# A change to a kernel

A Trainium2 kernel in raw Bass. Each change is traced through the code before it is run; then its result is given, and at the end why.

## The inputs

From the reference program:

~~~python
kernel_name = 'mk_flamingo_gated_d1_seqx_r2_9e9e82'
~~~

The reference program's inputs, by name, type and shape:

~~~text
x: float32 [32, 256, 512]
ctx_1024: float32 [32, 256, 512]
g_xattn: float32 [1]
g_ffn: float32 [1]
L0_xattn_w_q: float32 [512, 512]
L0_xattn_b_q: float32 [512]
L0_xattn_w_k: float32 [512, 512]
L0_xattn_b_k: float32 [512]
L0_xattn_w_v: float32 [512, 512]
L0_xattn_b_v: float32 [512]
L0_xattn_w_o: float32 [512, 512]
L0_xattn_b_o: float32 [512]
L0_ffn_weight: float32 [512, 512]
L0_ffn_bias: float32 [512]
~~~

## The kernel

This version passes the check below. Parts that the changes do not touch are left out, as marked.

~~~python
from contextlib import ExitStack
import concourse.bass as bass
from concourse import mybir
F32 = mybir.dt.float32
F32R = mybir.dt.float32r
BF16 = mybir.dt.bfloat16
F8 = mybir.dt.float8e4
ALU = mybir.AluOpType
ACT = mybir.ActivationFunctionType
AX = mybir.AxisListType
P = 128
HEADS = 16
# ... lines 13 to 18 left out
TIE = 2.0 ** -20
SLOTS = HEADS
# ... lines 21 to 33 stand in the diff
ADD_SLOT = 14
WSCALE_SLOT = 8
ROUND_SLOT = 11
# ... lines 37 to 44 stand in the diff
    T = S // P
    KC = D // P
    DK = D // HEADS
    NB = D // FP6_BLOCK
    SCALE = -float(DK) ** -0.5
    STEPS = B + STAGES - 1
# ... lines 51 to 62 stand in the diff
        return not isinstance(n, int) or n > 0
    with ExitStack() as es:
        def sb(name, shape, dt=F32):
            return es.enter_context(nc.sbuf_tensor(name, shape, dt))
        def pb(name):
            return es.enter_context(nc.psum_tensor(name, [P, 512], F32))
        def sem(name):
            return es.enter_context(nc.semaphore(name))
# ... lines 71 to 76 left out
        gate = sb("gate", [P, 2])
        bias_q = sb("bias_q", [P, KC])
        bias_k = sb("bias_k", [P, KC])
# ... lines 80 to 86 stand in the diff
        aT_lo = sb("aT_lo", [P, KC, S], F32R)
        cT_hi = sb("cT_hi", [P, KC, S], F32R)
        cT_lo = sb("cT_lo", [P, KC, S], F32R)
        q_hi = sb("q_hi", [P, 2, S], F32R)
        q_lo = sb("q_lo", [P, 2, S], F32R)
        k_hi = sb("k_hi", [P, 2, S], F32R)
        k_lo = sb("k_lo", [P, 2, S], F32R)
# ... lines 94 to 100 stand in the diff
        den = sb("den", [P, 2, T, HEADS])
# ... lines 102 to 109 stand in the diff
        var1 = sb("var1", [P, T])
        rstd1 = sb("rstd1", [P, T])
        stats2 = sb("stats2", [P, T, 6])
        mom2 = sb("mom2", [P, T, 2])
        var2 = sb("var2", [P, T])
        rstd2 = sb("rstd2", [P, T])
        amax = sb("amax", [P, T * NB])
        blk = sb("blk", [P, T * NB])
        blk_inv = sb("blk_inv", [P, T * NB])
        blk_up = sb("blk_up", [P, T * NB])
        free = all_probs[:, :, :].rearrange("p h k -> p (h k)")
# ... lines 121 to 140 stand in the diff
        whi_ok = sem("whi_ok")
        wlo_ok = sem("wlo_ok")
# ... lines 143 to 147 left out
        bv_lo_ok = sem("bv_lo_ok")
        addo_done = sem("addo_done")
# ... lines 150 to 156 stand in the diff
        va1 = sem("va1")
        rs1 = sem("rs1")
        xn_ok = sem("xn_ok")
        xb_ok = sem("xb_ok")
        st2, mo2, va2, rs2 = sem("st2"), sem("mo2"), sem("va2"), sem("rs2")
        done = {k: sem(f"{k}_done") for k in ("xT", "cT", "dT", "q", "k", "v", "o", "f")}
        hi_ok = {k: sem(f"{k}_hi_ok") for k in ("xT", "cT", "dT", "q", "k", "oT")}
        left = {k: sem(f"{k}_left") for k in ("xT", "cT", "dT", "q", "k", "v", "o", "f")}
        s_done = sem("s_done")
        max_ok = sem("max_ok")
# ... lines 167 to 170 left out
        pT_even = sem("pT_even")
        pT_odd = sem("pT_odd")
        av_done = sem("av_done")
        olo_ok = sem("olo_ok")
# ... lines 175 to 181 left out
        xf_ok = sem("xf_ok")
        def batch_of(t, b):
            return t[bass.ds(b, 1), :, :].rearrange("o (t p) d -> p (o t) d", p=P)
# ... lines 185 to 189 left out
            return b.rearrange("(c p) -> p c", p=P)
        def across(b):
            return b.partition_broadcast(P)
        def for_steps(step):
            for i in range(STEPS):
                step(i, i % X_RING)
        def weight_chunks(i, slot):
            for n, w in enumerate(WEIGHTS):
                for c, its_slot in enumerate(WEIGHT_SLOTS[w][1]):
                    if at(i, WEIGHT_SLOTS[w][0]) and slot == its_slot:
                        yield KC * n + c, w, c
        def place(ph, lag):
            return (ph - lag) % X_RING
        def side(ph, lag):
            return (ph - lag) % 2
# ... lines 205 to 224 stand in the diff
            def load_weight(w):
                for n, arrived in enumerate(raw_in[w]):
                    cols = slice(n * D // 2, (n + 1) * D // 2)
                    sp.dma_start(raw[w][:, :, cols],
                                 w_dram[w][:, cols].rearrange("(c p) d -> p c d", p=P)).then_inc(arrived, 16)
            def load_first():
                load_weight("k")
                load_weight("q")
                for t, src in ((gates[:, 0:1], g_xattn), (gates[:, 1:2], g_ffn)):
                    sp.dma_start(t, across(src)).then_inc(small_in, 16)
# ... lines 235 to 243 stand in the diff
                sp.wait_ge(wT_done, KC * (WEIGHTS.index("q") + 1))
                load_weight("o")
            def stack(kind, b, pair):
                dst, sources = (q_stack, (q_hi, q_lo, q_hi)) if kind == "q" else (k_stack, (k_hi, k_hi, k_lo))
                for j in range(GROUP):
                    for r, src in enumerate(sources):
                        h = 2 * GROUP * pair + j
                        sp.dma_start(dst[r * DK:(r + 1) * DK, h:h + GROUP + 1:GROUP, :].bitcast(F32),
                                     src[j * DK:(j + 1) * DK, :, :].bitcast(F32)).then_inc(
                                         stacked[kind][pair][j // 2], 16)
            def step(i, ph):
                if live(i - 2):
# ... lines 256 to 263 stand in the diff
                    sp.dma_start(cs[:, :, :], batch_of(ctx_in, i)).then_inc(c_in, 16)
                if at(i, 0):
                    load_first()
                if at(i, 1):
                    load_last()
                if live(i - 2):
# ... lines 270 to 278 stand in the diff
                        sp.wait_ge(max_ok, HEADS * (b - 1) + HEADS // 2)
                    else:
                        sp.wait_ge(left["k"], 2 * b + 1)
                    stack("k", b, 0)
# ... lines 283 to 290 stand in the diff
            nc.gpsimd.memset(causal[:, :], 0.0).then_inc(consts, 1)
            nc.gpsimd.memset(minus_half[:, :], -0.5).then_inc(consts, 1)
# ... lines 293 to 297 left out
            def divide(b, h, sd):
                pool.wait_ge(rden_ok, HEADS * b + h + 1)
                for t, cols in enumerate((slice(0, P), slice(P, 3 * P))):
                    p = probs[:, h % P_RING, cols]
# ... lines 302 to 325 stand in the diff
                    nc.gpsimd.tensor_tensor(blocks(wf_rows), blocks(wf_rows), wide(wblk_inv, FP6_BLOCK),
                                            ALU.mult).then_inc(wz_ok, 1)
                    pool.wait_ge(w8_ok, 1)
                    nc.gpsimd.tensor_tensor(blocks(wf_rows), blocks(w8_rows), wide(wblk_up, FP6_BLOCK),
                                            ALU.mult).then_inc(wd_ok, 1)
                for s in range(SLOTS):
                    lag, h = (2, s - 1) if s else (3, SLOTS - 1)
                    if live(i - lag):
                        divide(i - lag, h, side(ph, lag))
                    b = i - 1
                    if at(i, 1) and s == XB_SLOTS[0]:
                        pool.wait_ge(add_ok, 2)
                    if s in XB_SLOTS and live(b):
                        pool.wait_ge(xn_ok, 2 * b + 2)
                        xb = xs[:, place(ph, 1), XB_SLOTS.index(s), :]
                        nc.gpsimd.tensor_tensor(xb, xb, add_o[:, :], ALU.add).then_inc(xb_ok, 1)
                    if s == LN1_SLOT + 1 and live(i):
# ... lines 343 to 351 stand in the diff
            pe.wait_ge(ident_ok, 1)
            def three(out, a_hi, a_lo, b_hi, b_lo, chunks=range(KC)):
                for c in chunks:
                    nc.tensor.matmul(out, a_hi(c), b_hi(c), start=c == 0, stop=False)
# ... lines 356 to 361 stand in the diff
                elif w != "f" and c % 2 == 0:
                    pe.wait_ge(raw_in[w][c // 2], 16)
                if u >= len(weight_ps):
                    pe.wait_ge(wlo_ok, u - len(weight_ps) + 1)
                for m in range(KC):
                    last = nc.tensor.transpose(weight_ps[u % len(weight_ps)][:, m * P:(m + 1) * P],
                                               raw[w][:, m, c * P:(c + 1) * P], ident[:, :])
                last.then_inc(wT_done, 1)
# ... lines 370 to 376 stand in the diff
                bank = s_ps[h % 2]
                if h % 8 in (0, 2):
                    pe.wait_ge(stacked["q"][h // 8][h % 8 // 2], STACK_DMAS * 16 * (b + 1))
                    pe.wait_ge(stacked["k"][h // 8][h % 8 // 2], STACK_DMAS * 16 * (b + 1))
                if some(n - 1):
                    pe.wait_ge(max_ok, n - 1)
# ... lines 383 to 385 left out
            def transpose_probs(b, h):
                pe.wait_ge(div_ok, HEADS * b + h + 1)
                if some(n := 8 * b + h // 2):
                    pe.wait_ge(pT_odd if h % 2 else pT_even, n)
                for m in range(3):
# ... lines 391 to 415 stand in the diff
                if kind in ("xT", "cT", "dT"):
                    src = {"xT": xn, "cT": cs, "dT": yz}[kind]
                    if kind == "xT":
                        pe.wait_ge(xn_ok, 2 * b + half + 1)
# ... lines 420 to 423 left out
                    for c in range(KC):
                        last = nc.tensor.transpose(bank[:, c * P:(c + 1) * P], src[:, half, c * P:(c + 1) * P],
                                                   ident[:, :])
                elif kind in ("q", "k"):
# ... lines 428 to 432 left out
                    last = three(bank[:, m * S:(m + 1) * S],
# ... lines 434 to 436 left out
                else:
                    hi, lo, src = {"v": (cT_hi, cT_lo, "cT"), "o": (oT_hi, oT_lo, None),
                                   "f": (aT_hi, aT_lo, "dT")}[kind]
                    if part == 0 and kind == "o":
                        pe.wait_ge(olo_ok, 2 * b + 2)
                    elif part == 0:
                        pe.wait_ge(left[src], 2 * b + half + 1)
                    last = three(bank[:, :], lambda c: hi[:, c, tok], lambda c: lo[:, c, tok],
# ... lines 445 to 455 stand in the diff
                    pe.wait_ge(add_ok, 1)
# ... lines 457 to 470 stand in the diff
                        bias_through_o()
            for_steps(step)
        @block.scalar
        def _(act):
            def weight_hi(u, w, c):
                act.wait_ge(wT_done, u + 1)
                nc.scalar.activation(w_hi[w][:, c, :], weight_ps[u % len(weight_ps)][:, :], ACT.Copy,
                                     scale=weight_scale[w]).then_inc(whi_ok, 1)
            def gates_and_biases():
                act.wait_ge(small_in, 16 * 5)
                nc.scalar.activation(gate[:, :], gates[:, :], ACT.Tanh).then_inc(gate_ok, 1)
                nc.scalar.activation(bias_q[:, :], bias_q[:, :], ACT.Copy, scale=SCALE).then_inc(gate_ok, 1)
                nc.scalar.activation(oT_hi[:, :, 0:P], wide(bias_v[:, :], P), ACT.Copy).then_inc(bv_hi_ok, 1)
                act.wait_ge(gate_ok, 2)
            def exponentials(b, h, sd):
                n = HEADS * b + h
                act.wait_ge(max_ok, n + 1)
                for t, cols in enumerate((slice(0, P), slice(P, 3 * P))):
                    last = nc.scalar.activation(probs[:, h % P_RING, cols], probs[:, h % P_RING, cols], ACT.Exp,
# ... lines 490 to 504 stand in the diff
                            act.wait_ge(stacked[kind][1 - half][e], STACK_DMAS * 16 * n)
                    dst, bias = (q_hi, bias_q) if kind == "q" else (k_hi, bias_k)
                    for m in range(2):
                        last = nc.scalar.activation(dst[:, m, :], bank[:, m * S:(m + 1) * S], ACT.Identity,
                                                    bias=bias[:, 2 * half + m:2 * half + m + 1])
                    last.then_inc(hi_ok[kind], 1)
                else:
                    dst = cT_hi if kind == "cT" else aT_hi
                    if kind == "cT":
                        if some(n := 2 * b):
                            act.wait_ge(done["k"], n)
                            act.wait_ge(done["v"], n)
                    elif kind == "xT":
                        if some(n := 2 * (b - 3) + half + 1):
                            act.wait_ge(done["f"], n)
                    else:
                        act.wait_ge(done["q"], 2 * (min(b + 2, B - 1) if isinstance(b, int) else b + 2) + 2)
                    nc.scalar.activation(dst[:, :, half * P:(half + 1) * P],
                                         bank[:, :].rearrange("p (c k) -> p c k", c=KC),
                                         ACT.Copy).then_inc(hi_ok[kind], 1)
            def to_grid(b, t):
                act.wait_ge(gate_ok, 2)
                act.wait_ge(z_ok[t], b + 1)
                nc.scalar.activation(y8[:, t, :], yz[:, t, :], ACT.Copy, scale=GRID, bias=-TIE * GRID,
                                     saturate=False).then_inc(y8_ok[t], 1)
            def output_hi(b, r):
# ... lines 531 to 555 stand in the diff
                    if at(i, 1) and s == BIAS_SLOT:
                        gates_and_biases()
                    if at(i, 1) and s == ROUND_SLOT:
# ... lines 559 to 567 stand in the diff
            def weight_lo(u, w, c):
                dve.wait_ge(whi_ok, u + 1)
                nc.vector.scalar_tensor_tensor(w_lo[w][:, c, :], weight_ps[u % len(weight_ps)][:, :], weight_scale[w],
# ... lines 571 to 577 stand in the diff
                dve.wait_ge(wscale_ok, 1)
                nc.vector.tensor_scalar(wblk, wmax, 1.0 / FP6_MAX, SCALE_MIN, ALU.mult,
# ... lines 580 to 582 left out
                nc.vector.tensor_scalar(wblk_up, wblk, 1.0 / GRID, None, ALU.mult).then_inc(wscale_ok, 1)
# ... lines 584 to 590 stand in the diff
                dve.wait_ge(bv_hi_ok, 1)
                nc.vector.tensor_tensor(oT_lo[:, :, 0:P], wide(bias_v[:, :], P), oT_hi[:, :, 0:P].bitcast(F32),
                                        ALU.subtract).then_inc(bv_lo_ok, 1)
                dve.wait_ge(gate_ok, 2)
            def maxima(b, h, sd):
# ... lines 596 to 601 left out
                for t, cols in enumerate((slice(0, P), slice(P, 3 * P))):
                    last = nc.vector.tensor_tensor_reduce(
# ... lines 604 to 606 left out
            def moments(n, tiles, src, stats, mom, var, st, mo, va):
                for t in tiles:
                    last = nc.vector.bn_stats(stats[:, t, :], src[:, t, :])
                last.then_inc(st, 1)
                dve.wait_ge(ident_ok, 2)
                dve.wait_ge(st, n)
                for t in tiles:
                    last = nc.vector.bn_aggr(mom[:, t, :], stats[:, t, :])
                last.then_inc(mo, 1)
# ... lines 616 to 623 stand in the diff
                    for m in range(2):
                        last = nc.vector.scalar_tensor_tensor(
                            lo[:, m, :], bank[:, m * S:(m + 1) * S], bias[:, 2 * half + m:2 * half + m + 1],
                            hi[:, m, :].bitcast(F32), ALU.add, ALU.subtract)
                    last.then_inc(left[kind], 1)
# ... lines 629 to 644 stand in the diff
                    tok = slice(half * P, (half + 1) * P)
                    nc.vector.tensor_tensor(lo[:, :, tok], bank[:, :].rearrange("p (c k) -> p c k", c=KC),
                                            hi[:, :, tok].bitcast(F32), ALU.subtract).then_inc(left[kind], 1)
            def reciprocals(b, h, sd):
                dve.wait_ge(p_ok, HEADS * b + h + 1)
# ... lines 650 to 669 stand in the diff
                                        ALU.max).then_inc(blk_ok, 1)
                dve.wait_ge(blk_ok, 2 * b + t + 1)
# ... lines 672 to 677 stand in the diff
                        maxima(i - 2, s, side(ph, 2))
# ... lines 679 to 701 stand in the diff
                        bias_v_lo()
                    if at(i, 1) and s == WSCALE_SLOT:
                        weight_scales()
                    if at(i, 1) and s == ADD_SLOT + 1:
                        added()
# ... lines 707 to 719 stand in the diff
def kernel(**inputs):
# ... lines 721 to 726 left out
    for name in _INS:
        a = _np.ascontiguousarray(inputs[name])
        arrays[f"in_{name}"] = a
        args.append(nc.dram_tensor(f"in_{name}", a.shape, _mybir.dt.from_np(a.dtype), kind="ExternalInput").ap())
# ... lines 731 to 734 left out
~~~

## The check

Each version is built for the chip and then run in the instruction-level simulator with its race detector on. The run must end, and the outputs must be finite and agree with the reference within bounds. A version can fail by a data race, a semaphore race, a deadlock, NaN or inf, wrong values, a read of memory that it has not written, or a refusal by the build. The simulator fills memory that was never written with NaN and refuses most reads of bytes that still belong to an earlier tile.

## Change 1, to the kernel above

~~~diff
--- before.py
+++ after.py
@@ -21,13 +21,14 @@
 GROUP = 4
 PT_LAG = 3
 AV_HEADS = 2 * GROUP
-AV_LAG = 11
-OUT_SLOTS = ((AV_LAG + 1) % SLOTS, (AV_LAG + AV_HEADS + 1) % SLOTS)
+AV_SLOT = 3
+AV_STEPS = 3
 UNITS = [("cT", 0, 1), ("cT", 1, 1), ("q", 1, 2), ("dT", 0, 4), ("k", 0, 1), ("dT", 1, 4), ("f", 0, 4), ("xT", 0, 1),
          ("f", 1, 4), ("xT", 1, 1), ("o", 0, 3), ("o", 1, 3), ("q", 0, 1), ("v", 0, 1), ("k", 1, 1), ("v", 1, 1)]
-BANKS = (0, 1, 2, 0, 1, 2, 0, 1, 2, 0, 1, 2, 0, 1, 0, 2)
+LAST_O = ((1, ("dT", 0)), (4, ("dT", 1)), (4, ("o", 0)), (5, ("o", 1)), (9, ("f", 0)), (10, ("f", 1)))
+BANKS = 4
 PARTS = {"cT": 1, "xT": 1, "dT": 1, "q": 4, "k": 4, "v": 4, "o": 4, "f": 4}
-SLOT_PARTS = (2, 4, 4, 1, 1, 5, 4, 2, 3, 4, 4, 1, 3, 3, 3, 2)
+SLOT_PARTS = (2, 4, 4, 0, 2, 5, 4, 2, 3, 4, 3, 3, 3, 3, 2, 2)
 WEIGHT_SLOTS = {"k": (1, (0, 0, 0, 0)), "q": (1, (0, 0, 0, 0)), "v": (1, (6, 9, 9, 9)), "o": (1, (10, 12, 12, 13)),
                 "f": (1, (13, 14, 14, 14))}
 BIAS_SLOT = 1
@@ -37,8 +38,8 @@
 STAGES = 5
 XB_SLOTS = (9, 12)
 LN1_SLOT = 6
-XN_SLOT = SLOTS - 1
-X_RING = 4
+XN_SLOTS = (2, 3)
+X_RING = 5
 P_RING = 4
 def fused_kernel(nc, x, ctx_in, g_xattn, g_ffn, w_q, b_q, w_k, b_k, w_v, b_v, w_o, b_o, w_f, b_f, out):
     B, S, D = x.shape
@@ -51,12 +52,32 @@
     WEIGHTS = "kqvof"
     w_dram = dict(zip(WEIGHTS, (w_k, w_q, w_v, w_o, w_f)))
     STACK_DMAS = 3 * GROUP // 2
-    assert T == 2 and GROUP * DK == P and KC * GROUP == HEADS and len(UNITS) == len(BANKS)
-    parts = [(u, part) for u, (kind, _, _) in enumerate(UNITS) for part in range(PARTS[kind])]
-    slot_of = [s for s in range(SLOTS) for _ in range(SLOT_PARTS[s])]
-    assert len(parts) == len(slot_of)
+    assert T == 2 and GROUP * DK == P and KC * GROUP == HEADS
     def live(b):
         return not isinstance(b, int) or 0 <= b < B
+    usual = [(u, part) for u, (kind, _, _) in enumerate(UNITS) for part in range(PARTS[kind])]
+    slot_of = [s for s in range(SLOTS) for _ in range(SLOT_PARTS[s])]
+    assert len(usual) == len(slot_of)
+    lag_of = {(kind, half): lag for kind, half, lag in UNITS}
+    work = {}
+    for i in range(STEPS):
+        if i == B + 2:
+            for s, (kind, half) in LAST_O:
+                work.setdefault((i, s), []).extend((kind, half, i - lag_of[kind, half], p) for p in range(PARTS[kind]))
+        else:
+            for (u, part), s in zip(usual, slot_of):
+                kind, half, lag = UNITS[u]
+                if live(i - lag):
+                    work.setdefault((i, s), []).append((kind, half, i - lag, part))
+    taken = []
+    for i in range(STEPS):
+        for s in range(SLOTS):
+            if s == AV_SLOT and live(i - AV_STEPS):
+                taken += [("av", r, i - AV_STEPS) for r in range(2)]
+            taken += [(kind, half, b) for kind, half, b, part in work.get((i, s), ()) if part == 0]
+            if (i, s) == (1, ADD_SLOT):
+                taken.append(("bias", 0, 0))
+    place_of = {who: n for n, who in enumerate(taken)}
     def at(i, n):
         return isinstance(i, int) and i == n
     def some(n):
@@ -80,7 +101,8 @@
         bias_v = sb("bias_v", [P, KC])
         add_o = sb("add_o", [P, D])
         add_f = sb("add_f", [P, D])
-        xs = sb("xs", [P, X_RING, T, D])
+        xs_yz = sb("xs_yz", [P, X_RING + 1, T, D])
+        xs, yz = xs_yz[:, :X_RING], xs_yz[:, X_RING]
         cs = sb("cs", [P, T, D])
         xn = sb("xn", [P, T, D])
         aT_hi = sb("aT_hi", [P, KC, S], F32R)
@@ -94,7 +116,7 @@
         q_stack = sb("q_stack", [3 * DK, HEADS, S], F32R)
         k_stack = sb("k_stack", [3 * DK, HEADS, S], F32R)
         vs = sb("vs", [P, 2, T, D])
-        all_probs = sb("all_probs", [P, P_RING + AV_HEADS, 3 * P])
+        all_probs = sb("all_probs", [P, P_RING + HEADS, 3 * P])
         probs = all_probs[:, :P_RING, :]
         probsT = all_probs[:, P_RING:, :]
         neg_max = sb("neg_max", [P, 2, T, HEADS])
@@ -102,8 +124,6 @@
         rden = sb("rden", [P, 2, T, HEADS])
         oT_hi = sb("oT_hi", [P, KC, S], F32R)
         oT_lo = sb("oT_lo", [P, KC, S], F32R)
-        x1 = sb("x1", [P, 2, T, D])
-        yz = sb("yz", [P, T, D])
         y8 = sb("y8", [P, T, D], F8)
         stats1 = sb("stats1", [P, T, 6])
         mom1 = sb("mom1", [P, T, 2])
@@ -121,20 +141,19 @@
         x_places = xs[:, 2:4].rearrange("p r t d -> p (r t) d")
         raw = {"k": vs[:, :, :, :].rearrange("p n t d -> p (n t) d"), "q": x_places,
                "v": free[:, :KC * D].rearrange("p (c d) -> p c d", c=KC),
-               "o": x_places, "f": x1[:, :, :, :].rearrange("p n t d -> p (n t) d")}
+               "o": x_places, "f": xs_yz[:, X_RING - 1:].rearrange("p r t d -> p (r t) d")}
         wf_rows = raw["f"].rearrange("p c d -> p (c d)")
         w8_rows = free[:, KC * D:KC * D + KC * D // 4].bitcast(F8)
         wmax, wblk, wblk_inv, wblk_up = (free[:, KC * D + KC * D // 4 + n * KC * NB:][:, :KC * NB] for n in range(4))
         weight_scale = {"q": SCALE, "k": 1.0, "v": 1.0, "o": gate[:, 0:1], "f": gate[:, 1:2]}
-        proj = [pb(f"proj{n}") for n in range(max(BANKS) + 1)]
+        proj = [pb(f"proj{n}") for n in range(BANKS)]
         s_ps = [pb(f"s_ps{n}") for n in range(2)]
         pT_ps = [pb(f"pT_ps{n}") for n in range(2)]
-        oT_ps = pb("oT_ps")
         weight_ps = s_ps + pT_ps
         consts = sem("consts")
         ident_ok = sem("ident_ok")
         small_in = sem("small_in")
-        raw_in = {w: [sem(f"raw_{w}_in{n}") for n in range(2)] for w in WEIGHTS if w != "f"}
+        raw_in = {w: [sem(f"raw_{w}_in{n}") for n in range(2)] for w in WEIGHTS}
         added_in = sem("added_in")
         gate_ok = sem("gate_ok")
         wT_done = sem("wT_done")
@@ -150,7 +169,7 @@
         add_ok = sem("add_ok")
         x_in = sem("x_in")
         c_in = sem("c_in")
-        x1_moved = [sem(f"x1_moved{n}") for n in range(2)]
+        out_moved = sem("out_moved")
         stacked = {k: [[sem(f"{k}_stacked{n}_{e}") for e in range(2)] for n in range(2)] for k in "qk"}
         st1 = sem("st1")
         mo1 = sem("mo1")
@@ -205,20 +224,16 @@
         def transposed_head(i, s):
             lag = 2 if s >= PT_LAG else 3
             return lag, i - lag, (s - PT_LAG) % SLOTS
-        def finished(slot, ago=1):
-            for (u, part), at_slot in zip(parts, slot_of):
-                kind, half, lag = UNITS[u]
-                if at_slot == (slot - ago) % SLOTS and part == PARTS[kind] - 1:
-                    yield u, kind, half, lag + (slot < ago)
-        def bank_before(u, i):
-            bank = BANKS[u]
-            while True:
-                u, i = (u - 1, i) if u else (len(UNITS) - 1, i - 1)
-                if isinstance(i, int) and i < 0:
-                    return None
-                kind, half, lag = UNITS[u]
-                if BANKS[u] == bank and live(i - lag):
-                    return kind, 2 * (i - lag) + half + 1
+        def finished(i, s, ago=1):
+            n = SLOTS * i + s - ago
+            for kind, half, b, part in work.get((n // SLOTS, n % SLOTS), ()):
+                if part == PARTS[kind] - 1:
+                    yield kind, half, b
+        def bank_of(kind, half, b):
+            return proj[place_of[kind, half, b] % BANKS]
+        def bank_before(kind, half, b):
+            n = place_of[kind, half, b] - BANKS
+            return taken[n] if n >= 0 else None
         block = es.enter_context(nc.Block())
         @block.sync
         def _(sp):
@@ -235,9 +250,9 @@
                 for t, src in ((bias_q, b_q), (bias_k, b_k), (bias_v, b_v)):
                     sp.dma_start(t[:, :], column(src), allow_slow_non_contiguous=True).then_inc(small_in, 16)
             def load_last():
-                for n, arrived in enumerate(x1_moved):
-                    sp.dma_start(x1[:, n, :, :], w_f[n * S:(n + 1) * S, :].rearrange("(c p) d -> p c d", p=P)).then_inc(
-                        arrived, 16)
+                for n, arrived in enumerate(raw_in["f"]):
+                    sp.dma_start(raw["f"][:, 2 * n:2 * n + 2, :],
+                                 w_f[n * S:(n + 1) * S, :].rearrange("(c p) d -> p c d", p=P)).then_inc(arrived, 16)
                 load_weight("v")
                 for t, src in ((add_o, b_o), (add_f, b_f)):
                     sp.dma_start(t[:, :], across(src)).then_inc(added_in, 16)
@@ -256,8 +271,12 @@
                     sp.wait_ge(left["k"], 2 * (i - 2) + 2)
                     stack("k", i - 2, 1)
                 if live(i):
-                    if some(n := 2 * i):
-                        sp.wait_ge(xn_ok, n)
+                    if i == 1:
+                        sp.wait_ge(xn_ok, 2)
+                    elif 1 < i < X_RING:
+                        sp.wait_ge(wT_done, KC * len(WEIGHTS))
+                    elif i >= X_RING:
+                        sp.wait_ge(out_moved, 16 * T * (i - X_RING + 1))
                     sp.dma_start(xs[:, place(ph, 0), :, :], batch_of(x, i)).then_inc(x_in, 16)
                     if some(n := 2 * i):
                         sp.wait_ge(done["cT"], n)
@@ -270,9 +289,10 @@
                     sp.wait_ge(left["q"], 2 * (i - 2) + 2)
                     stack("q", i - 2, 1)
                 if live(i - 4):
-                    sp.wait_ge(left["f"], 2 * (i - 4) + 2)
-                    sp.dma_start(batch_of(out, i - 4), x1[:, side(ph, 4), :, :]).then_inc(
-                        x1_moved[side(ph, 4)], 16)
+                    for half in range(T):
+                        sp.wait_ge(left["f"], 2 * (i - 4) + half + 1)
+                        sp.dma_start(out[i - 4, half * P:(half + 1) * P, :], xs[:, place(ph, 4), half, :]).then_inc(
+                            out_moved, 16)
                 b = i - 1
                 if live(b):
                     if some(b):
@@ -283,8 +303,7 @@
                     sp.wait_ge(left["q"], 2 * b + 1)
                     stack("q", b, 0)
             for_steps(step)
-            for n in range(2):
-                sp.wait_ge(x1_moved[n], 16 + 16 * (B // 2))
+            sp.wait_ge(out_moved, 16 * T * B)
         @block.gpsimd
         def _(pool):
             nc.gpsimd.memset(ident[:, :], 0.0).then_inc(consts, 1)
@@ -302,24 +321,25 @@
                     last = nc.gpsimd.tensor_tensor(p, p, rden[:, sd, t, h:h + 1].to_broadcast([P, (1 + t) * P]),
                                                    ALU.mult)
                 last.then_inc(div_ok, 1)
-            def deviation(b, t, _):
+            def deviation(b, t):
                 pool.wait_ge(va2, 2 * b + t + 1)
                 nc.gpsimd.tensor_tensor(rstd2[:, t:t + 1], var2[:, t:t + 1], minus_half[:, t:t + 1],
                                         ALU.pow).then_inc(rs2, 1)
-            def scaled(b, t, _):
+            def scaled(b, t):
                 pool.wait_ge(inv_ok, 2 * b + t + 1)
                 nc.gpsimd.tensor_tensor(blocks(yz[:, t, :]), blocks(yz[:, t, :]),
                                         wide(blk_inv[:, t * NB:(t + 1) * NB], FP6_BLOCK),
                                         ALU.mult).then_inc(z_ok[t], 1)
-            def dequantised(b, t, _):
+            def dequantised(b, t):
                 pool.wait_ge(ident_ok, 2)
                 pool.wait_ge(y8_ok[t], b + 1)
                 nc.gpsimd.tensor_tensor(blocks(yz[:, t, :]), blocks(y8[:, t, :]),
                                         wide(blk_up[:, t * NB:(t + 1) * NB], FP6_BLOCK),
                                         ALU.mult).then_inc(xd_ok, 1)
-            def with_bias(b, t, sd):
+            def with_bias(b, t):
                 pool.wait_ge(y_ok, 2 * b + t + 1)
-                nc.gpsimd.tensor_tensor(x1[:, sd, t, :], x1[:, sd, t, :], add_f[:, :], ALU.add).then_inc(xf_ok, 1)
+                x1 = xs[:, b % X_RING, t, :]
+                nc.gpsimd.tensor_tensor(x1, x1, add_f[:, :], ALU.add).then_inc(xf_ok, 1)
             def step(i, ph):
                 if at(i, 1):
                     pool.wait_ge(wscale_ok, 4)
@@ -343,9 +363,9 @@
                         pool.wait_ge(va1, i + 1)
                         nc.gpsimd.tensor_tensor(rstd1[:, :], var1[:, :], minus_half[:, :], ALU.pow).then_inc(rs1, 1)
                     for ago, stage in ((1, deviation), (4, scaled), (7, dequantised), (9, with_bias)):
-                        for _, kind, half, lag in finished(s, ago):
-                            if kind == "o" and live(i - lag):
-                                stage(i - lag, half, side(ph, lag))
+                        for kind, half, of in finished(i, s, ago):
+                            if kind == "o":
+                                stage(of, half)
             for_steps(step)
         @block.tensor
         def _(pe):
@@ -356,6 +376,14 @@
                     nc.tensor.matmul(out, a_hi(c), b_lo(c), start=False, stop=False)
                     last = nc.tensor.matmul(out, a_lo(c), b_hi(c), start=False, stop=c == KC - 1)
                 return last
+            def free_bank(kind, half, b):
+                before = bank_before(kind, half, b)
+                if before and before[0] == "av":
+                    pe.wait_ge(olo_ok, 2 * before[2] + before[1] + 1)
+                elif before and before[0] == "bias":
+                    pe.wait_ge(add_ok, 1)
+                elif before:
+                    pe.wait_ge(left[before[0]], 2 * before[2] + before[1] + 1)
             def transpose_weight(u, w, c):
                 if w == "f" and c == 0:
                     pe.wait_ge(wd_ok, 1)
@@ -370,7 +398,8 @@
             def bias_through_o():
                 pe.wait_ge(bv_lo_ok, 1)
                 pe.wait_ge(wlo_ok, KC * (WEIGHTS.index("o") + 1))
-                three(oT_ps[:, :], lambda c: oT_hi[:, c, 0:P], lambda c: oT_lo[:, c, 0:P],
+                free_bank("bias", 0, 0)
+                three(bank_of("bias", 0, 0)[:, :], lambda c: oT_hi[:, c, 0:P], lambda c: oT_lo[:, c, 0:P],
                       lambda c: w_hi["o"][:, c, :], lambda c: w_lo["o"][:, c, :]).then_inc(addo_done, 1)
             def scores(b, h):
                 n = HEADS * b + h
@@ -391,25 +420,27 @@
                     last = nc.tensor.transpose(pT_ps[h % 2][:, m * P:(m + 1) * P],
                                                probs[:, h % P_RING, m * P:(m + 1) * P], ident[:, :])
                 last.then_inc(pT_done, 1)
-            def weigh_values(b, r, sd):
-                pe.wait_ge(pT_even, 8 * b + 4 * r + 4)
-                pe.wait_ge(pT_odd, 8 * b + 4 * r + 4)
+            def weigh_values(b, sd):
+                pe.wait_ge(pT_even, 8 * b + 8)
+                pe.wait_ge(pT_odd, 8 * b + 8)
                 pe.wait_ge(left["v"], 2 * b + 2)
-                if some(n := 2 * b + r):
-                    pe.wait_ge(olo_ok, n)
-                for half in range(2):
-                    for kt in range(T):
-                        for j in range(GROUP):
-                            d = (AV_HEADS * r + GROUP * half + j) * DK
-                            last = nc.tensor.matmul(
-                                oT_ps[j * DK:(j + 1) * DK, half * S + kt * P:(half + 1) * S], vs[:, sd, kt, d:d + DK],
-                                probsT[:, GROUP * half + j, 2 * P * kt:2 * P + P * kt], start=kt == 0,
-                                stop=kt == T - 1, tile_position=(0, j * DK))
-                last.then_inc(av_done, 1)
-            def unit(u, part, kind, half, b, i):
-                bank = proj[BANKS[u]]
-                if part == 0 and (before := bank_before(u, i)):
-                    pe.wait_ge(left[before[0]], before[1])
+                for r in range(2):
+                    free_bank("av", r, b)
+                    bank = bank_of("av", r, b)
+                    for half in range(2):
+                        for kt in range(T):
+                            for j in range(GROUP):
+                                h = AV_HEADS * r + GROUP * half + j
+                                last = nc.tensor.matmul(
+                                    bank[j * DK:(j + 1) * DK, half * S + kt * P:(half + 1) * S],
+                                    vs[:, sd, kt, h * DK:(h + 1) * DK],
+                                    probsT[:, h, 2 * P * kt:2 * P + P * kt], start=kt == 0,
+                                    stop=kt == T - 1, tile_position=(0, j * DK))
+                    last.then_inc(av_done, 1)
+            def unit(kind, half, b, part):
+                bank = bank_of(kind, half, b)
+                if part == 0:
+                    free_bank(kind, half, b)
                 if part == 0 and at(b, 0) and kind in WEIGHTS:
                     pe.wait_ge(wlo_ok, KC * (WEIGHTS.index(kind) + 1))
                 tok = slice(half * P, (half + 1) * P)
@@ -445,11 +476,6 @@
                                  lambda c: w_hi[kind][:, c, :], lambda c: w_lo[kind][:, c, :], (part,))
                 if part == PARTS[kind] - 1:
                     last.then_inc(done[kind], 1)
-            def units(i, s):
-                for (u, part), its_slot in zip(parts, slot_of):
-                    kind, half, lag = UNITS[u]
-                    if its_slot == s and live(i - lag):
-                        unit(u, part, kind, half, i - lag, i)
             def step(i, ph):
                 if at(i, 2):
                     pe.wait_ge(wlo_ok, len(WEIGHTS) * KC)
@@ -457,14 +483,13 @@
                 for s in range(SLOTS):
                     if live(i - 2):
                         scores(i - 2, s)
-                    if s % AV_HEADS == AV_LAG % AV_HEADS:
-                        lag = 2 if s >= AV_LAG else 3
-                        if live(i - lag):
-                            weigh_values(i - lag, (s - AV_LAG) // AV_HEADS % 2, side(ph, lag))
+                    if s == AV_SLOT and live(i - AV_STEPS):
+                        weigh_values(i - AV_STEPS, side(ph, AV_STEPS))
                     lag, b, h = transposed_head(i, s)
                     if live(b):
                         transpose_probs(b, h)
-                    units(i, s)
+                    for kind, half, of, part in work.get((i, s), ()):
+                        unit(kind, half, of, part)
                     for chunk in weight_chunks(i, s):
                         transpose_weight(*chunk)
                     if at(i, 1) and s == ADD_SLOT:
@@ -490,15 +515,15 @@
                                                 scale=-1.0, bias=neg_max[:, sd, t, h:h + 1],
                                                 accum_out=den[:, sd, t, h:h + 1])
                 last.then_inc(p_ok, 1)
-            def unit(u, kind, half, b, sd):
-                bank = proj[BANKS[u]]
+            def unit(kind, half, b):
+                bank = bank_of(kind, half, b)
                 if kind in ("o", "f"):
                     return
                 act.wait_ge(done[kind], 2 * b + half + 1)
                 if kind == "v":
                     if some(n := 2 * (b - 1)):
                         act.wait_ge(av_done, n)
-                    nc.scalar.activation(vs[:, sd, half, :], bank[:, :], ACT.Copy).then_inc(left["v"], 1)
+                    nc.scalar.activation(vs[:, side(b, 0), half, :], bank[:, :], ACT.Copy).then_inc(left["v"], 1)
                 elif kind in ("q", "k"):
                     if some(n := b + half):
                         for e in range(2):
@@ -531,25 +556,24 @@
                 act.wait_ge(av_done, 2 * b + r + 1)
                 if some(n := 2 * b):
                     act.wait_ge(done["o"], n)
-                nc.scalar.activation(oT_hi[:, 2 * r:2 * r + 2, :].rearrange("p m s -> p (m s)"), oT_ps[:, :],
+                nc.scalar.activation(oT_hi[:, 2 * r:2 * r + 2, :].rearrange("p m s -> p (m s)"),
+                                     bank_of("av", r, b)[:, :],
                                      ACT.Copy).then_inc(hi_ok["oT"], 1)
             def step(i, ph):
                 for s in range(SLOTS):
-                    for u, kind, half, lag in finished(s):
-                        if live(i - lag):
-                            unit(u, kind, half, i - lag, side(ph, lag))
-                    if s == OUT_SLOTS[1] and live(i - 3):
-                        output_hi(i - 3, 1)
-                    if s == OUT_SLOTS[0] and live(i - 2):
-                        output_hi(i - 2, 0)
+                    for kind, half, of in finished(i, s):
+                        unit(kind, half, of)
+                    if s == AV_SLOT + 1 and live(i - AV_STEPS):
+                        for r in range(2):
+                            output_hi(i - AV_STEPS, r)
                     if live(i - 2):
                         exponentials(i - 2, s, side(ph, 2))
                     lag, b, h = transposed_head(i, s)
                     if live(b) and h % 2:
                         act.wait_ge(pT_done, HEADS * b + h + 1)
-                        if some(n := 2 * b + h // AV_HEADS):
-                            act.wait_ge(av_done, n)
-                        nc.scalar.activation(probsT[:, h % AV_HEADS, :], pT_ps[1][:, 0:3 * P],
+                        if some(b):
+                            act.wait_ge(av_done, 2 * (b - 1) + h // AV_HEADS + 1)
+                        nc.scalar.activation(probsT[:, h, :], pT_ps[1][:, 0:3 * P],
                                              ACT.Copy).then_inc(pT_odd, 1)
                     for chunk in weight_chunks(i, s - 1):
                         weight_hi(*chunk)
@@ -559,9 +583,9 @@
                         act.wait_ge(wz_ok, 1)
                         nc.scalar.activation(w8_rows, wf_rows, ACT.Copy, scale=GRID, bias=-TIE * GRID,
                                              saturate=False).then_inc(w8_ok, 1)
-                    for _, kind, half, lag in finished(s, 6):
-                        if kind == "o" and live(i - lag):
-                            to_grid(i - lag, half)
+                    for kind, half, of in finished(i, s, 6):
+                        if kind == "o":
+                            to_grid(of, half)
             for_steps(step)
         @block.vector
         def _(dve):
@@ -571,7 +595,7 @@
                                                w_hi[w][:, c, :].bitcast(F32), ALU.mult,
                                                ALU.subtract).then_inc(wlo_ok, 1)
             def weight_scales():
-                for arrived in x1_moved:
+                for arrived in raw_in["f"]:
                     dve.wait_ge(arrived, 16)
                 nc.vector.tensor_reduce(wmax, blocks(wf_rows), AX.X, ALU.max,
                                         apply_absolute_value=True).then_inc(wscale_ok, 1)
@@ -584,7 +608,7 @@
             def added():
                 dve.wait_ge(added_in, 16 * 2)
                 dve.wait_ge(addo_done, 1)
-                nc.vector.scalar_tensor_tensor(add_o[:, :], add_o[:, :], gate[:, 0:1], oT_ps[:, :], ALU.mult,
+                nc.vector.scalar_tensor_tensor(add_o[:, :], add_o[:, :], gate[:, 0:1], bank_of("bias", 0, 0)[:, :], ALU.mult,
                                                ALU.add).then_inc(add_ok, 1)
                 nc.vector.tensor_scalar(add_f[:, :], add_f[:, :], gate[:, 1:2], None, ALU.mult).then_inc(add_ok, 1)
             def bias_v_lo():
@@ -616,8 +640,9 @@
                 dve.wait_ge(mo, n)
                 nc.vector.tensor_scalar(var[:, tiles[0]:tiles[-1] + 1], mom[:, tiles[0]:tiles[-1] + 1, 1], LN_EPS, None,
                                         ALU.add).then_inc(va, 1)
-            def unit(u, kind, half, b, pl, sd):
-                bank = proj[BANKS[u]]
+            def unit(kind, half, b):
+                bank = bank_of(kind, half, b)
+                x1 = xs[:, b % X_RING]
                 if kind in ("q", "k"):
                     dve.wait_ge(hi_ok[kind], 2 * b + half + 1)
                     hi, lo, bias = (q_hi, q_lo, bias_q) if kind == "q" else (k_hi, k_lo, bias_k)
@@ -629,16 +654,13 @@
                 elif kind == "o":
                     dve.wait_ge(done["o"], 2 * b + half + 1)
                     dve.wait_ge(xb_ok, 2 * b + half + 1)
-                    dve.wait_ge(x1_moved[sd], 16 + 8 * b - 8 * sd)
-                    nc.vector.tensor_tensor(x1[:, sd, half, :], bank[:, :], xs[:, pl, half, :],
-                                            ALU.add).then_inc(left["o"], 1)
+                    nc.vector.tensor_tensor(x1[:, half, :], bank[:, :], x1[:, half, :], ALU.add).then_inc(left["o"], 1)
                     dve.wait_ge(left["o"], 2 * b + half + 1)
-                    moments(2 * b + half + 1, (half,), x1[:, sd], stats2, mom2, var2, st2, mo2, va2)
+                    moments(2 * b + half + 1, (half,), x1, stats2, mom2, var2, st2, mo2, va2)
                 elif kind == "f":
                     dve.wait_ge(done["f"], 2 * b + half + 1)
                     dve.wait_ge(xf_ok, 2 * b + half + 1)
-                    nc.vector.tensor_tensor(x1[:, sd, half, :], bank[:, :], x1[:, sd, half, :],
-                                            ALU.add).then_inc(left["f"], 1)
+                    nc.vector.tensor_tensor(x1[:, half, :], bank[:, :], x1[:, half, :], ALU.add).then_inc(left["f"], 1)
                 elif kind != "v":
                     dve.wait_ge(hi_ok[kind], 2 * b + half + 1)
                     hi, lo = (cT_hi, cT_lo) if kind == "cT" else (aT_hi, aT_lo)
@@ -650,20 +672,21 @@
                 nc.vector.reciprocal(rden[:, sd, :, h], den[:, sd, :, h]).then_inc(rden_ok, 1)
             def output_lo(b, r):
                 dve.wait_ge(hi_ok["oT"], 2 * b + r + 1)
-                nc.vector.tensor_tensor(oT_lo[:, 2 * r:2 * r + 2, :].rearrange("p m s -> p (m s)"), oT_ps[:, :],
+                nc.vector.tensor_tensor(oT_lo[:, 2 * r:2 * r + 2, :].rearrange("p m s -> p (m s)"),
+                                        bank_of("av", r, b)[:, :],
                                         oT_hi[:, 2 * r:2 * r + 2, :].rearrange("p m s -> p (m s)").bitcast(F32),
                                         ALU.subtract).then_inc(olo_ok, 1)
-            def normalise(b, t, sd):
+            def normalise(b, t):
                 dve.wait_ge(rs2, 2 * b + t + 1)
                 if some(b):
                     dve.wait_ge(done["dT"], 2 * b + t - 1)
-                nc.vector.tensor_scalar(yz[:, t, :], x1[:, sd, t, :], mom2[:, t, 0:1], rstd2[:, t:t + 1],
+                nc.vector.tensor_scalar(yz[:, t, :], xs[:, b % X_RING, t, :], mom2[:, t, 0:1], rstd2[:, t:t + 1],
                                         ALU.subtract, ALU.mult).then_inc(y_ok, 1)
-            def block_maxima(b, t, _):
+            def block_maxima(b, t):
                 dve.wait_ge(y_ok, 2 * b + t + 1)
                 nc.vector.tensor_reduce(amax[:, t * NB:(t + 1) * NB], blocks(yz[:, t, :]), AX.X,
                                         ALU.max, apply_absolute_value=True).then_inc(amax_ok, 1)
-            def scales(b, t, _):
+            def scales(b, t):
                 own = slice(t * NB, (t + 1) * NB)
                 dve.wait_ge(amax_ok, 2 * b + t + 1)
                 nc.vector.tensor_scalar(blk[:, own], amax[:, own], 1.0 / FP6_MAX, SCALE_MIN, ALU.mult,
@@ -672,6 +695,12 @@
                 nc.vector.reciprocal(blk_inv[:, own], blk[:, own])
                 nc.vector.tensor_scalar(blk_up[:, own], blk[:, own], 1.0 / GRID, None,
                                         ALU.mult).then_inc(inv_ok, 1)
+            def normal_rows(b, t):
+                dve.wait_ge(rs1, b + 1)
+                if some(n := 2 * b):
+                    dve.wait_ge(done["xT"], n)
+                nc.vector.tensor_scalar(xn[:, t, :], xs[:, b % X_RING, t, :], mom1[:, t, 0:1], rstd1[:, t:t + 1],
+                                        ALU.subtract, ALU.mult).then_inc(xn_ok, 1)
             def step(i, ph):
                 for s in range(SLOTS):
                     if live(i - 2):
@@ -679,23 +708,23 @@
                     lag, h = (2, s - 1) if s else (3, SLOTS - 1)
                     if live(i - lag):
                         reciprocals(i - lag, h, side(ph, lag))
+                    if s in XN_SLOTS and i > 1 and live(i - 1):
+                        normal_rows(i - 1, XN_SLOTS.index(s))
                     lag, b, h = transposed_head(i, s)
                     if live(b) and h % 2 == 0:
                         dve.wait_ge(pT_done, HEADS * b + h + 1)
-                        if some(n := 2 * b + h // AV_HEADS):
-                            dve.wait_ge(av_done, n)
-                        nc.vector.tensor_copy(probsT[:, h % AV_HEADS, :], pT_ps[0][:, 0:3 * P]).then_inc(pT_even, 1)
+                        if some(b):
+                            dve.wait_ge(av_done, 2 * (b - 1) + h // AV_HEADS + 1)
+                        nc.vector.tensor_copy(probsT[:, h, :], pT_ps[0][:, 0:3 * P]).then_inc(pT_even, 1)
                     for ago, stage in ((4, scales), (3, block_maxima), (2, normalise)):
-                        for _, kind, half, lag in finished(s, ago):
-                            if kind == "o" and live(i - lag):
-                                stage(i - lag, half, side(ph, lag))
-                    for u, kind, half, lag in finished(s):
-                        if live(i - lag):
-                            unit(u, kind, half, i - lag, place(ph, lag), side(ph, lag))
-                    if s == OUT_SLOTS[1] and live(i - 3):
-                        output_lo(i - 3, 1)
-                    if s == OUT_SLOTS[0] and live(i - 2):
-                        output_lo(i - 2, 0)
+                        for kind, half, of in finished(i, s, ago):
+                            if kind == "o":
+                                stage(of, half)
+                    for kind, half, of in finished(i, s):
+                        unit(kind, half, of)
+                    if s == AV_SLOT + 1 and live(i - AV_STEPS):
+                        for r in range(2):
+                            output_lo(i - AV_STEPS, r)
                     for chunk in weight_chunks(i, s - 1):
                         weight_lo(*chunk)
                     if at(i, 1) and s == ADD_SLOT - 1:
@@ -707,13 +736,9 @@
                     if s == LN1_SLOT and live(i):
                         dve.wait_ge(x_in, 16 * (i + 1))
                         moments(i + 1, (0, 1), xs[:, place(ph, 0)], stats1, mom1, var1, st1, mo1, va1)
-                    if s == XN_SLOT and live(i):
-                        dve.wait_ge(rs1, i + 1)
-                        if some(n := 2 * i):
-                            dve.wait_ge(done["xT"], n)
+                    if i == 0 and s == SLOTS - 1:
                         for t in range(T):
-                            nc.vector.tensor_scalar(xn[:, t, :], xs[:, place(ph, 0), t, :], mom1[:, t, 0:1],
-                                                    rstd1[:, t:t + 1], ALU.subtract, ALU.mult).then_inc(xn_ok, 1)
+                            normal_rows(0, t)
             for_steps(step)
 _INS = ["x", "ctx_1024", "g_xattn", "g_ffn", "L0_xattn_w_q", "L0_xattn_b_q", "L0_xattn_w_k", "L0_xattn_b_k",
         "L0_xattn_w_v", "L0_xattn_b_v", "L0_xattn_w_o", "L0_xattn_b_o", "L0_ffn_weight", "L0_ffn_bias"]
~~~

### Trace

1. Hunks in order.
 - Constants: `AV_SLOT`/`AV_STEPS` replace `AV_LAG`. `BANKS = 4`, new `SLOT_PARTS` and `LAST_O`, `XN_SLOTS = (2, 3)`, `X_RING` goes 4 to 5.
 - Tables `work`, `taken`, `place_of` give each unit its slot and PSUM bank.
 - SBUF: `xs_yz` holds five x places and `yz`. `x1` goes and is now the x place itself. `probsT` has 16 heads.
 - PSUM: four `proj` banks, no `oT_ps`. Semaphores: `raw_in["f"]` and `out_moved` replace `x1_moved`.
 - SP: new waits before the x load, output stored per half.
 - Pool: stages lose `sd`. PE: `free_bank`, both AV rounds in slot 3. ACT and DVE: the same tables, `normal_rows`, the v writer indexed by `side(b, 0)`.

2. Space. D = 512, S = 256, KC = 4. PSUM is 4 + 2 + 2 = 8 banks, which fits. SBUF per partition, taking ten f32 weight halves from the `.bitcast(F32)` uses: weights 81920, `xs_yz` 24576, `cs` and `xn` 8192, aT and cT 16384, q and k halves 8192, stacks 32768, `vs` 8192, `all_probs` 30720, oT 8192, `y8` 1024, adds 4096. The sum is 224256. Old `xs`+`x1`+`yz` was 28672 and `all_probs` 18432, so growth is 8192. Identity, mask and statistics add about 2 to 3 KB against 229376. The declarations of the weights and the mask are left out. The same count for the passing kernel gives 216064, already above 208 KiB, so that reserve is not what binds here. No refusal follows.

3. Does the part table cover every unit? The parts total 46, and 2+4+4+0+2+5+4+2+3+4+3+3+3+3+2+2 = 46. This gives cT in slot 0, q1 in 1, dT0 in 2, k0 in 2 and 4, dT1 in 4, f0 and xT0 in 5, f1 in 6, xT1 in 7, o0 in 7 and 8, o1 in 9, q0 in 10 and 11, v0 in 11 and 12, k1 in 12 and 13, v1 in 14 and 15. At i = B+2 only lags 3 and 4 are live: o for B-1, dT and f for B-2. `LAST_O` names exactly those six.

4. Banks. In step 1 the takers are cT0, cT1, k0, xT0, xT1, q0, v0, k1, v1, bias, at places 0 to 9. The bias takes bank 1 after q0 and waits `left["q"]` 1. Place 13 then waits `add_ok` 1. In a middle step k0 is n, av is n+1 and n+2, dT1 is n+3, and f0 at n+4 waits `left["k"]`. An av bank is released by `olo_ok`, which DVE raises after `hi_ok["oT"]`, so both readers are finished. PE walks the same order as `taken`.

5. Can two x loads in flight mix on `x_in`? Load 1 waits `xn_ok` 2. Load i from 2 follows `sp.wait_ge(left["k"], 2 * (i - 2) + 2)`, raised by DVE in slot 14 of step i-1, behind that engine's `x_in` wait of 16*i in slot 6. The prior load has landed.

6. Raw weights in the x ring. Places 2 and 3 hold q then o; place 4 and `yz` hold f. Loads 2 to 4 wait `wT_done` 20, after all the transposes, and f's were issued after `wd_ok`. DVE writes `yz` in step 3, past `whi_ok` 20. Load 5 waits `out_moved` 32, all that has been issued on it by then. These accesses are ordered.

7. In-place x1. o waits `xb_ok`, `normalise` raises `y_ok` before Pool adds `add_f`, and f waits `xf_ok`. The store waits `left["f"]` per half. `normal_rows(i-1)` runs in slots 2 and 3, before the moments of slot 6 overwrite `mom1`. aT before dT(B-1) lacks a direct wait on f(B-2), but ACT waits `done["dT"]`, and the Trainium skill's TensorE page states that matmuls complete in program order.

8. Does `X_RING = 5` suit everything derived from `ph`? `for_steps` still passes `i % X_RING`. `place(ph, lag)` is `(ph - lag) % X_RING`, equal to b % 5. `side` is still `(ph - lag) % 2`. With a ring of 4 the wrap kept parity. With 5 it does not: i = 4 gives ph 4, i = 5 gives ph 0.

9. AV by hand. ACT writes `vs[:, side(b, 0), half, :]`, so v(2) goes to side 0 and v(3) to side 1. PE calls `weigh_values(i - AV_STEPS, side(ph, AV_STEPS))`.
 - i = 3: ph 3, side 0, b = 0, right.
 - i = 4: ph 4, side 1, b = 1, right.
 - i = 5: ph 0, side(0, 3) = 1, b = 2, while v(2) stands in side 0.
 - i = 6: ph 1, side(1, 3) = 0, b = 3, again the wrong side.
 At i = 5 side 1 holds v(3) if it exists, else v(1). Batch 2's probabilities weight another batch's values.

10. Softmax at the same wrap. At i = 4 `exponentials(2, 15, side(4, 2))` writes `den` side 0. At i = 5, s = 0, `reciprocals(2, 15, side(0, 3))` reads side 1, batch 1's denominator. Pool's divide takes side 1 as well and so uses that stale reciprocal. It is written and positive, so finite.

11. Is either wrong read also a race? `pT_odd` 24 comes from ACT in step 5 slot 2, behind ACT's evacuation of v1(3) at slot 0, and PE waits for it before the AV of batch 2. v(5) waits `av_done` 8, past the AV of batches 2 and 3. For `den` and `rden`, DVE's `p_ok` waits and the chain through `div_ok` and `pT_done` order reuse. Every such read is ordered, of written bytes, but of the wrong batch.

12. Does the batch count reach it? B is 32, from the shape of `x`. The fault needs batch 2 live, that is B of at least 3. With B = 2 no batch is live at lag 2 or 3 in step 5. The new branch `elif i >= X_RING` under `live(i)` only matters for B above 5, as here.

13. Weighing. Slots, banks, ring waits and space close. The parity of `side` under an odd ring fails on every schedule once batch 2 exists, without a deadlock or an unordered access. The forecast is finite outputs with wrong values from batch 2 on.

Verdict before the run: it gives wrong values (chance of passing: 7 in 100).

### Result

The version failed with a data race.

~~~text
RaceCondition: Single-core race (core 0)
WRITE(k_stack) without proper synchronization with prior op READ(k_stack) which is PE instruction #401, but this WRITE is only synchronized with PE instructions through #391. The current op is SDMA packets on HWDGE queue of SP (qSPDynamicHW) engines 0,1,2,3,4,5,6,7,8,9,10,11,12,13,14,15 (#104 on engine 0).
Prior Instruction I-4827 :  PE Matmult wait:S[max_ok]>=14 out=[dt.float32@s_ps1_set+128:[[512, 128], [1, 256]]] in=[dt.float32r@k_stack_set+3840:[[4096, 96], [1, 256]], dt.float32r@q_stack_set+3968:[[4096, 96], [1, 128]]] start_tensor_calc=True stop_tensor_calc=True tile_size=(128, 128) tile_position=(0, 0) 
Current Instruction I-168 :  SP DMACopy out=[dt.float32@k_stack_set+2816:[[4096, 32], [1024, 2], [1, 256]]] in=[dt.float32@k_hi_set+49152:[[512, 32], [256, 2], [1, 256]]] queue=qSPDynamicHW mode=Copy oob_is_err=True cce_op=AluOpType.bypass single_packet=False ant_dge_precooked=False  update:S[k_stacked1_1]+=16
~~~

## Trying a fix

The prior PE read is head 15 of batch 0: 3840 = 15 * 256, and `max_ok` 14 is n - 1. The racing SP copy writes heads 11 and 15 (2816 = 11 * 256, step 1024) on `k_stacked1_1`: `stack("k", i - 2, 1)` for batch 1. Its only printed wait is `left["k"]` 4. Under the old `SLOT_PARTS` k1 ended in slot 14, so DVE raised that count in slot 15, behind `maxima` of head 15. The new row ends k1 in slot 13, so the count comes in slot 14, covering head 14 only. A repair must order the copy after head 15; `max_ok` at `HEADS * (i - 2)` does, keeping the schedule. The other stack waits still cover their heads. The trace's steps 8 to 10, the `side` parity, are mended too: a phase modulo `2 * X_RING` serves both rings.

~~~diff
--- before.py
+++ after.py
@@ -212,5 +212,5 @@
         def for_steps(step):
             for i in range(STEPS):
-                step(i, i % X_RING)
+                step(i, i % (2 * X_RING))
         def weight_chunks(i, slot):
             for n, w in enumerate(WEIGHTS):
@@ -270,4 +270,6 @@
                 if live(i - 2):
                     sp.wait_ge(left["k"], 2 * (i - 2) + 2)
+                    if some(n := HEADS * (i - 2)):
+                        sp.wait_ge(max_ok, n)
                     stack("k", i - 2, 1)
                 if live(i):
~~~

DVE raises `max_ok` 16b in slot 15 of step b + 1, likely after `s_done` of head 15, and nothing there needs the copy SP now delays to step b + 2, so no deadlock follows. Later counts come from the same engine, after those counted. Phase modulo 10 keeps `place` at b % 5 and `side` at b % 2. The risk left is a left-out line that uses `ph` directly, or another slot-based order in later steps. Chance of passing: 80 in 100.

The patched version passed the check.

The pass bears out the missing order on `k_stack`. The patched version was not run on a chip. The wait cures the race and is a little wider than the race needs: the copies to heads 8, 9, 10, 12, 13 and 14 now also wait for head 15. No run had the wait without the phase hunk, so no run shows that the hunk was needed. "covering head 14 only" should read heads up to 14. That `max_ok` follows the scores rests on left-out lines, a guess marked "likely"; the pass agrees with it, since the detector then found the copy ordered.

## Why change 1 failed

A copy into a stack must follow the last PE read of the heads it overwrites. The rule comes from the code and the message. For `stack("k", i - 2, 1)`, DVE's program order supplied this before the change, with no wait that named it. A chip has the hazard too: the Trainium skill's architecture page calls unsynchronised concurrent access to one memory real. If the copy lands first, batch 0's head 15 meets batch 1's keys.

The trace in hindsight. No step visited reuse of `k_stack`. Step 3 correctly placed k1 in slots 12 and 13 and step 5 placed `left["k"]` in slot 14, but only its value for x loads was used. The old table was never summed, so the loss of one slot went unseen. Setting `sp.wait_ge(left["k"], 2 * (i - 2) + 2)` beside `scores(i - 2, s)` in slot 15 would have shown that head 15 was unordered.

Step 13's "Slots, banks, ring waits and space close" was therefore false for slots, and the race comes at i = 3, before the wrap. Step 13's forecast of finite outputs with wrong values, and the verdict with it, was not what the run gave.

Steps 8 to 10 found a second fault that the code supports: `side` under `i % X_RING` with a ring of 5, wrong from i = 5 if batch 2 is live. The failing run stopped before it and never reported it. The patched version does not have it: under `i % (2 * X_RING)`, `side(5, 3)` is 0, while `place` still reduces by `X_RING`.

To carry over. When a schedule table moves a producer's last part to an earlier slot, recount every wait on its semaphore, and check whether that wait also stood in for an instruction that now comes after the increment on the same engine, such as the `maxima` that proved the old buffer was read.
